# A change to a kernel

A Trainium2 kernel in raw Bass. Each change is traced through the code before it is run; then its result is given, and at the end why.

## The inputs

From the reference program:

~~~python
kernel_name = 'mk_cond_resid_d4_seqx_r8_10d49c'
~~~

The reference program's inputs, by name, type and shape:

~~~text
x: float32 [128, 32, 128]
cond_8: float32 [128, 8]
L0_cond_skill_gate: float32 [8, 128, 512]
L0_cond_skill_up: float32 [8, 128, 512]
L0_cond_skill_down: float32 [8, 512, 128]
L0_cond_shared_gate: float32 [128, 512]
L0_cond_shared_up: float32 [128, 512]
L0_cond_shared_down: float32 [512, 128]
L1_cond_W_base: float32 [128, 128]
L1_cond_b_base: float32 [128]
L1_cond_As: float32 [8, 16, 128]
L1_cond_Bs: float32 [8, 128, 16]
L2_cond_weight: float32 [8, 128, 128]
L2_cond_mask: float32 [128, 128]
L2_cond_bias: float32 [128]
L3_cond_W_up: float32 [8, 256, 128]
L3_cond_b_up: float32 [8, 256]
L3_cond_W_gate: float32 [8, 256, 128]
L3_cond_b_gate: float32 [8, 256]
L3_cond_W_down: float32 [8, 128, 256]
L3_cond_b_down: float32 [8, 128]
~~~

## The kernel

This version passes the check below. Parts that the changes do not touch are left out, as marked.

~~~python
from contextlib import ExitStack
import numpy as np
import concourse.bass as bass
from concourse import mybir
ALU = mybir.AluOpType
ACT = mybir.ActivationFunctionType
AX_X = mybir.AxisListType.X
F32 = mybir.dt.float32
F32R = mybir.dt.float32r
BF16 = mybir.dt.bfloat16
I32 = mybir.dt.int32
POOL = (mybir.EngineType.Pool,)
PE = (mybir.EngineType.PE,)
ACTE = (mybir.EngineType.Activation,)
P = 128
B, S, F = 128, 32, 128
E, I0, I3, R = 8, 512, 256, 16
TOPK, LAYERS = 2, 12
TB = P // S
TB_SHIFT = TB.bit_length() - 1
T0 = (B * TOPK + E * (TB - 1)) // TB
T3 = (B + E * (TB - 1)) // TB
N0, N3 = T0 * TB, T3 * TB
G = 16
NG = B // G
W0 = 3 * I0
W3 = 3 * I3
B3 = 2 * I3 + F
ZC = P // G
SC = S // ZC
LOADC = 4
CREDIT = 2
C_ID, C_U, C_ONE, C_B = 0, 128, 256, 384
# ... lines 34 to 39 left out
C_S = C_Q + TB
C_REP = C_S + 1
C_G = C_REP + P
C_END = C_G + NG
# ... lines 44 to 54 stand in the diff
def reusable(n):
    return n + 1
def constants():
    c = np.zeros((P, C_END), np.float32)
# ... lines 59 to 63 left out
    c[:, C_Q:C_Q + TB] = p[:, None] // S == np.arange(TB)
    c[:, C_S] = p % S
    c[:, C_DESC:C_DESC + E] = E - np.arange(E)
    c[:, C_IOTA:C_IOTA + N0] = np.arange(N0)
    c[:, C_T4:C_T4 + 72] = TB * np.arange(72)
    c[:, C_ZC] = p % ZC
    c[:, C_REP:C_REP + P] = p[:, None] % G == p[None, :] // ZC
    c[:, C_G:C_G + NG] = p[:, None] // G == np.arange(NG)
    for row in range(KY):
        for half in (0, 64):
            c[half + row, C_Y + Y_PART[row // E]] = 1
    return c
def build(nc, consts_d, cond_d, xt_d, w0_d, w1_d, cond_er_d, b1_d, w2_d, mask_d, condt_d, b2_d, w3_d, b3_d, out_d):
    z_d = nc.dram_tensor("layer0_slots", (N0 * S, F), F32, kind="Internal").ap()
    w2_split = nc.dram_tensor("layer2_weight_parts", (3, E, P, F), BF16, kind="Internal").ap()
    b3_split = nc.dram_tensor("layer3_bias_split", (2, P, E * B3 // P), F32, kind="Internal").ap()
    with ExitStack() as ctx:
        def sb(name, shape, dt=F32):
            return ctx.enter_context(nc.sbuf_tensor(name, shape, dt))
        def sem(name):
            return ctx.enter_context(nc.semaphore(name))
        SIZE_A, SIZE_B, SIZE_C, SIZE_D, SIZE_W = 98304, 32768, 16384, 24576, 24576
        SIZE_ALL = SIZE_A + SIZE_B + SIZE_C + SIZE_D + SIZE_W
        sb("arena", [P, SIZE_ALL // 4])
        A = nc.sbuf_base - SIZE_ALL
        RB = A + SIZE_A
        RC = RB + SIZE_B
        RD = RC + SIZE_C
        RW = RD + SIZE_D
        def at(name, offset, shape, dt=F32):
            return nc.alloc_sbuf_tensor_at(name, shape, dt, offset=offset)
        wx = at("expert_weights", A, [P, E, 2, W0], F32R)
        xt = at("x_hi_lo", RB, [P, B, 2, S], F32R)
        xraw = at("x_raw", RC, [P, B, S])
        res = at("residual", RC, [P, B, S])
        ws = at("shared_weights", RD, [P, 2, W0], F32R)
        stage = at("weight_stage", RD + 12288, [P, 2, W0])
        gt = at("gelu_out", RW, [P, 2, 512])
        h = at("hidden", RW + 4096, [P, 2, 512])
        hh = at("hidden_hi", RW + 8192, [P, 2, 512], F32R)
        hl = at("hidden_lo", RW + 12288, [P, 2, 512], F32R)
        xs = at("tile_x", RW + 16384, [P, 2, 2, TB, S], F32R)
        ysb = at("tile_out", RW + 18432, [P, 2, 2, F])
        yres = at("tile_rest", RW + 20480, [P, 2, F])
        cmp_t = at("tile_compare", RW + 20480, [P, E, 72])
        tmp3 = at("slot_tmp3", RW + 16384, [P, 2, N3])
        sel0 = at("slot_onehot0", RW + 22784, [P, N0], BF16)
        sel3 = at("slot_onehot3", RW + 23360, [P, N3], BF16)
        before3 = at("slot_before3", RW + 23680, [P, N3], BF16)
        w2raw = at("w2_raw", RD, [P, E, F])
        w2p = at("w2_parts", RD + 4096, [P, 3, E, F], BF16)
        mask = at("mask", RD + 12288, [P, F])
        w1raw = at("w1_raw", RD + 12800, [P, 3 * F])
        er_raw = at("cond_er_raw", RD + 14336, [P, B])
        yraw = at("cond_t_raw", RD + 14848, [P, B])
        yp = at("cond_t_parts", RD + 15360, [P, 3, B], BF16)
        ysum = at("cond_t_sum", RD + 16128, [P, B])
# ... lines 121 to 127 stand in the diff
        x1 = at("x1", A + 96256, [P, 3, 512])
        x1h = at("x1_hi", A + 102400, [P, 3, 512], F32R)
# ... lines 130 to 139 stand in the diff
        w3raw = at("w3_raw", RD, [P, E // 2, W3])
        RH = A + 32768
        st = at("silu_out", RH, [P, 2, I3])
        h3 = at("hidden3", RH + 2048, [P, 2, I3])
# ... lines 144 to 146 left out
        osb = at("tile_out3", RH + 12288, [P, 4, F])
        yres3 = at("tile_rest3", RH + 14336, [P, 2, F])
        kc = sb("constants", [P, C_END])
        kb = sb("constants_bf16", [P, 4 * P], BF16)
        ident = kc[:, C_ID:C_ID + P]
        ident_b, before, ones, batch = (kb[:, n * P:(n + 1) * P] for n in range(4))
# ... lines 153 to 171 left out
        slot3 = sb("batch_slot3", [1, B], I32)
# ... lines 173 to 177 left out
        w1 = sb("w1_hi_lo", [P, 2, 3 * F], F32R)
        er = sb("cond_er", [P, B])
        ystk = sb("cond_stack", [P, B], BF16)
        b1 = sb("b1", [P, 1])
        b2 = sb("b2", [P, 1])
        ps = ctx.enter_context(nc.psum_tensor("ps", [P, 8, 512], F32))
# ... lines 184 to 195 stand in the diff
        ld_c = sem("ld_constants")
        ld_x = [sem(f"ld_x{i}") for i in range(LOADC)]
        ld_w = [sem(f"ld_stage{i}") for i in range(2)]
        stage_free = sem("stage_free")
# ... lines 200 to 221 left out
        (m_xs, m_gate, m_up, m_gelu, m_mul, m_turn, m_hi, m_lo, m_down, m_rest, m_out) = (
            sem("moe_" + n) for n in ("xs", "gate", "up", "gelu", "mul", "turn", "hi", "lo", "down", "rest", "out"))
        z_done = sem("z_stored")
        z_free = sem("z_free")
# ... lines 226 to 240 stand in the diff
        row_set = sem("out_row_set")
        stored = [sem(f"out_stored{i}") for i in range(4)]
        block = ctx.enter_context(nc.Block())
        @block.sync
        def _(sp):
# ... lines 246 to 250 left out
            sp.dma_start(b2[:, :], b2_d).then_inc(ld_c, 16)
            nb = B // LOADC
# ... lines 253 to 256 left out
            with sp.Fori(0, E // 2) as i:
                for half in range(2):
                    e = 2 * i + half
                    sp.wait_ge(stage_free, e + 1)
                    if half == 1:
                        sp.wait_ge(ws_lo, 1)
                    sp.dma_start(stage[:, 1 - half, :], w0_d[bass.ds(e, 1)].rearrange("a p n -> p (a n)")).then_inc(
                        ld_w[1 - half], 16)
# ... lines 265 to 269 left out
            def store_pair(i):
                sp.wait_ge(m_out, finished(2 * i + 1))
                for half in range(2):
                    sp.dma_start(z_d[bass.ds(2 * P * i + P * half, P), :],
                                 ysb[:, bass.ds(i % 2, 1), half, :].rearrange("p a n -> p (a n)")).then_inc(z_done, 16)
# ... lines 275 to 288 left out
            for done, count in ((w2_split_done, 48), (b3_rows, 32), (y_stk, 1), (er_done, 1), (w1_lo, 1)):
                sp.wait_ge(done, count)
            for half in range(2):
                row = 64 * half
                for parts in (3, 2, 1):
                    sp.dma_start(wstk[row:row + E * parts, :, :],
                                 w2_split[0:parts, :, 64 * half:64 * half + 64].rearrange("k g o t -> (k g) o t")).then_inc(w2_stack, 16)
                    row += E * parts
            with sp.Fori(PREPARED + 2, T0 // 2 - 1) as i:
                store_and_free(i)
            store_pair(T0 // 2 - 1)
            for e in range(E):
# ... lines 301 to 313 stand in the diff
                    sp.wait_ge(stored[k], 16 * (i + 1))
                    sp.sem_inc(out_free, 1)
            for k in range(T3 % 4):
                sp.wait_ge(stored[k], 16 * (T3 // 4 + 1))
        @block.gpsimd
        def _(pool):
            pool.sem_inc(m_up, CREDIT)
            pool.sem_inc(stage_free, CREDIT)
            for g in range(2, NG):
                pool.wait_ge(x_hi, g + 1)
                pool.wait_ge(x_lo, g)
                pool.tensor_tensor(xt[:, g * G:(g + 1) * G, 1, :], xraw[:, g * G:(g + 1) * G, :],
                                   xt[:, g * G:(g + 1) * G, 0, :].bitcast(F32), ALU.subtract).then_inc(x_lo, 1)
            with pool.Fori(0, E // 2) as i:
                for half in range(2):
                    e = 2 * i + half
                    pool.wait_ge(wx_hi, e + 1)
                    pool.tensor_tensor(wx[:, bass.ds(e, 1), 1, :].rearrange("p a n -> p (a n)"), stage[:, 1 - half, :],
                                       wx[:, bass.ds(e, 1), 0, :].rearrange("p a n -> p (a n)").bitcast(F32),
                                       ALU.subtract).then_inc(wx_lo, 1)
# ... lines 334 to 337 left out
            def bring(dst, src, table, i, used, ready):
                _, rows = nc.values_load_multi_w_load_instructions(
                    table[0:1, bass.ds(2 * TB * i, 2 * TB)], engines=POOL, min_val=0, max_val=B - 1,
                    skip_runtime_bounds_check_because="the table holds batches")
                for half in range(2):
                    pool.wait_ge(used, reusable(2 * i + half))
                    for q in range(TB):
                        last = pool.tensor_copy(dst[:, half, :, q, :],
                                                src[:, bass.ds(rows[TB * half + q], 1), :, :].rearrange("p a k s -> p (a k) s"))
                    last.then_inc(ready, 1)
# ... lines 348 to 350 left out
            def gather(n):
                if n >= 3:
                    pool.wait_ge(l_turn, n - 2)
                for k in range(TOPK):
                    pool.indirect_dma_start(gath[:, n % 3, k, :], None, z_rows,
                                            bass.IndirectOffsetOnAxis(ap=idx[:, n, k:k + 1], axis=0)).then_inc(ld_g[n % 3], 16)
            def w3_lo_part(e):
                pool.wait_ge(w3_hi, e + 1)
                pool.tensor_tensor(w3[:, e, 1, :], w3_raw(e), w3[:, e, 0, :].bitcast(F32), ALU.subtract).then_inc(w3_lo[1], 1)
            pool.wait_ge(z_done, 16 * T0)
            for n in range(3):
                gather(n)
            pool.memset(x3s[:, :, :], 0.0).then_inc(x3_clear, 1)
            for g in range(-2, NG + 1):
                if 3 <= g + 4 < NG:
                    gather(g + 4)
                if g + 2 < NG:
                    n = g + 2
                    pool.wait_ge(l_x1h, n + 1)
                    pool.tensor_tensor(x1l[:, n % 3, :], x1[:, n % 3, :], x1h[:, n % 3, :].bitcast(F32), ALU.subtract).then_inc(l_x1l, 1)
                if 0 <= g + 1 < NG:
# ... lines 372 to 381 stand in the diff
            def store(i, k, last=False):
                t = 4 * i + k
                pool.wait_ge(e_out, finished(t))
                pool.wait_ge(row_set, t + 1)
                if not last:
                    pool.wait_ge(out_free, t + 2)
                    pool.tensor_copy(row_now[:, (k + 1) % 4:(k + 1) % 4 + 1], row3[:, bass.ds(t + 1, 1)]).then_inc(row_set, 1)
                pool.indirect_dma_start(out_d.rearrange("b s f -> (b s) f"),
                                        bass.IndirectOffsetOnAxis(ap=row_now[:, k:k + 1], axis=0),
# ... lines 391 to 396 left out
            store(T3 // 4, 1, last=True)
        @block.scalar
        def _(act):
# ... lines 400 to 404 left out
            for g in range(NG):
                if g == 2:
                    act.wait_ge(ld_w[0], 16)
                    act.copy(ws[:, 0, :], stage[:, 0, :]).then_inc(ws_hi, 1)
                act.wait_ge(ld_x[g * LOADC // NG], 16)
                act.copy(xt[:, g * G:(g + 1) * G, 0, :], xraw[:, g * G:(g + 1) * G, :]).then_inc(x_hi, 1)
            def sh_gelu_chunk(n, c):
                act.wait_ge(sh_gate, n + 1)
                act.wait_ge(sh_mul, reusable(n))
                act.activation(gt[:, c % 2, :], bank(2 * (c % 2)), ACT.Gelu_apprx_tanh).then_inc(sh_gelu, 1)
            def sh_hi_chunk(n, c):
                act.wait_ge(sh_mul, finished(n))
                act.wait_ge(sh_down, reusable(n))
                act.copy(hh[:, c % 2, :], h[:, c % 2, :]).then_inc(sh_hi, 1)
            def expert_hi(e, buf, count):
                act.wait_ge(ld_w[buf], 16 * count)
                act.copy(wx[:, bass.ds(e, 1), 0, :].rearrange("p a n -> p (a n)"), stage[:, buf, :]).then_inc(wx_hi, 1)
            def sh_act(g, last, e, buf, count):
                for c in range(4):
                    if not (last and c == 3):
# ... lines 425 to 434 left out
            def gelu(t, par):
                act.wait_ge(m_gate, t + 1)
                act.wait_ge(m_mul, reusable(t))
                act.activation(gt[:, par, :], bank(2 * par), ACT.Gelu_apprx_tanh).then_inc(m_gelu, 1)
            def hi(t, par):
                act.wait_ge(m_turn, finished(t))
                act.wait_ge(m_down, reusable(t))
                act.copy(hh[:, par, :], bank(4 + par)).then_inc(m_hi, 1)
            def rest(t, par):
                act.wait_ge(m_down, finished(t))
                act.wait_ge(m_out, reusable(t))
                act.copy(yres[:, par, :], ps[:, 6 + par, F:2 * F]).then_inc(m_rest, 1)
# ... lines 447 to 449 left out
            with act.Fori(0, T0 // 2 - 1) as i:
                for par in range(2):
                    gelu(2 * i + 2 + par, par)
                    hi(2 * i + 1 + par, 1 - par)
                    rest(2 * i + par, par)
            hi(T0 - 1, 1)
            rest(T0 - 2, 0)
            rest(T0 - 1, 1)
            act.activation(sc[:, 7:8], kc[:, 0:1], ACT.Silu)
# ... lines 459 to 476 stand in the diff
                    slot3[0:1, n * G:(n + 1) * G], engines=ACTE, min_val=0, max_val=N3 - 1,
                    skip_runtime_bounds_check_because="the table holds slots")
                return slots
            def w3_hi_part(e):
# ... lines 481 to 488 stand in the diff
                    mix_first(g + 3)
                if 0 <= g + 2 < NG:
                    n = g + 2
# ... lines 492 to 494 left out
                    act.copy(x1h[:, n % 3, :], x1[:, n % 3, :]).then_inc(l_x1h, 1)
                if 0 <= g + 1 < NG:
                    n = g + 1
                    act.wait_ge(l_hs, n + 1)
# ... lines 499 to 522 stand in the diff
                act.wait_ge(e_in, t + 1)
                act.wait_ge(e_mul, reusable(t))
                act.activation(st[:, par, :], bank(par, I3), ACT.Silu).then_inc(e_silu, 1)
            def hi3(t, par):
                act.wait_ge(e_turn, finished(t))
                act.wait_ge(e_down, reusable(t))
                act.copy(h3h[:, par, :], bank(2 + par, I3)).then_inc(e_hi, 1)
            def rest3(t, k):
# ... lines 531 to 537 stand in the diff
            silu(1, 1)
            hi3(0, 0)
            with act.Fori(0, (T3 - 2) // 4) as i:
# ... lines 541 to 549 left out
        def _(dve):
# ... lines 551 to 562 left out
            dve.tensor_copy(ident_r[:, 0:P], ident).then_inc(consts_done, 1)
            dve.tensor_scalar(ident_r[:, P:2 * P], ident, 0.0, None, ALU.mult).then_inc(consts_done, 1)
            dve.tensor_copy(ident_r[:, 2 * P:3 * P], ident).then_inc(consts_done, 1)
# ... lines 566 to 571 left out
            step(dve.scalar_tensor_tensor(out=rt[:, 3, :], in0=oh[:, 0, :], scalar=-3.0e38, in1=cond[:, :],
                                          op0=ALU.mult, op1=ALU.add))
# ... lines 574 to 578 left out
            dve.tensor_tensor(pair[:, 0:E], oh[:, 0, :], oh[:, 1, :], ALU.add).then_inc(pair_done, 1)
# ... lines 580 to 582 left out
            dve.tensor_tensor(ws[:, 1, :], stage[:, 0, :], ws[:, 0, :].bitcast(F32), ALU.subtract).then_inc(ws_lo, 1)
            for g in range(2):
                dve.wait_ge(x_hi, g + 1)
                dve.tensor_tensor(xt[:, g * G:(g + 1) * G, 1, :], xraw[:, g * G:(g + 1) * G, :],
                                  xt[:, g * G:(g + 1) * G, 0, :].bitcast(F32), ALU.subtract).then_inc(x_lo, 1)
# ... lines 588 to 606 left out
            def route_slots():
# ... lines 608 to 613 left out
                dve.scalar_tensor_tensor(out=sel0[:, :], in0=iota, scalar=pos[:, 1:2], in1=sel0[:, :],
                                         op0=ALU.is_equal, op1=ALU.add).then_inc(sel_done, 1)
# ... lines 616 to 641 left out
            def route_tables():
# ... lines 643 to 656 left out
                dve.tensor_scalar(idx[:, :, :], expanded[:, 0], float(ZC), kc[:, C_ZC:C_ZC + 1], ALU.mult, ALU.add).then_inc(tables, 3)
            def sh_mul_chunk(n, c):
# ... lines 659 to 661 left out
                dve.tensor_tensor(h[:, c % 2, :], gt[:, c % 2, :], bank(2 * (c % 2) + 1), ALU.mult).then_inc(sh_mul, 1)
            def sh_lo_chunk(n, c):
                dve.wait_ge(sh_hi, n + 1)
                dve.tensor_tensor(hl[:, c % 2, :], h[:, c % 2, :], hh[:, c % 2, :].bitcast(F32), ALU.subtract).then_inc(sh_lo, 1)
            def sh_result(g):
                dve.wait_ge(sh_down, finished(4 * g + 3))
                cols = res[:, g * G:(g + 1) * G, :].rearrange("p b s -> p (b s)")
                dve.tensor_tensor(cols, bank(4 + g % 2), xraw[:, g * G:(g + 1) * G, :].rearrange("p b s -> p (b s)"),
                                  ALU.add).then_inc(sh_out, 1)
# ... lines 671 to 683 left out
            def mul(t, par):
# ... lines 685 to 687 left out
                dve.tensor_tensor(h[:, par, :], gt[:, par, :], bank(2 * par + 1), ALU.mult).then_inc(m_mul, 1)
            def lo(t, par):
                dve.wait_ge(m_hi, t + 1)
                dve.tensor_tensor(hl[:, par, :], bank(4 + par), hh[:, par, :].bitcast(F32), ALU.subtract).then_inc(m_lo, 1)
            def result(i, par):
                t = 2 * i + par
                dve.wait_ge(m_rest, finished(t))
                dve.tensor_tensor(ysb[:, bass.ds(i % 2, 1), par, :].rearrange("p a n -> p (a n)"), yres[:, par, :],
                                  bank(6 + par, F), ALU.add).then_inc(m_out, 1)
# ... lines 697 to 701 left out
            def w1_parts():
# ... lines 703 to 705 left out
                dve.tensor_tensor(w1[:, 1, :], w1raw[:, :], w1[:, 0, :].bitcast(F32), ALU.subtract).then_inc(w1_lo, 1)
# ... lines 707 to 721 left out
            def y_stack():
                late_step(dve.tensor_scalar(ysum[:, :], yp[:, 0, :], kc[:, C_Y:C_Y + 1], None, ALU.mult))
                late_step(dve.scalar_tensor_tensor(out=ysum[:, :], in0=yp[:, 1, :], scalar=kc[:, C_Y + 1:C_Y + 2], in1=ysum[:, :],
                                                   op0=ALU.mult, op1=ALU.add))
                dve.scalar_tensor_tensor(out=ystk[:, :], in0=yp[:, 2, :], scalar=kc[:, C_Y + 2:C_Y + 3], in1=ysum[:, :],
                                         op0=ALU.mult, op1=ALU.add).then_inc(y_stk, 1)
                dve.tensor_copy(b3h[:, :], b3raw[:, :]).then_inc(b3_hi, 1)
                dve.wait_ge(b3_hi, 1)
                dve.tensor_tensor(b3l[:, :], b3raw[:, :], b3h[:, :].bitcast(F32), ALU.subtract).then_inc(b3_lo, 1)
# ... lines 731 to 759 left out
            def mix(n):
                dve.wait_ge(mix1, n + 1)
                dve.scalar_tensor_tensor(out=gath[:, n % 3, 0, :], in0=gath[:, n % 3, 1, :], scalar=wtx[:, n, 1:2],
                                         in1=gath[:, n % 3, 0, :], op0=ALU.mult, op1=ALU.add).then_inc(mix2, 1)
            def cols(g):
                return res[:, g * G:(g + 1) * G, :].rearrange("p b s -> p (b s)").rearrange("p (m s) -> p s m", s=SC)
            def grp(ap):
# ... lines 767 to 792 stand in the diff
                    mix(g + 3)
                if 0 <= g + 2 < NG:
                    n = g + 2
                    dve.wait_ge(l_turn, n + 1)
                    if n >= 3:
                        dve.wait_ge(l_x1l, n - 2)
# ... lines 799 to 805 stand in the diff
                    if n >= 1:
                        dve.wait_ge(l_hsl, n)
                    dve.tensor_tensor(by_batch(hs[:, :]), by_batch(bank(1)),
                                      er[:, None, n * G:(n + 1) * G].unsqueeze(3).to_broadcast([P, SC, G, ZC]), ALU.mult).then_inc(l_hs, 1)
                if 0 <= g < NG:
# ... lines 811 to 824 stand in the diff
                        dve.tensor_copy(w3[:, e, 0, :], w3_raw(e)).then_inc(w3_hi, 1)
                for e in W3_STEP.get(g, ()):
                    if e % 2 == 0:
                        w3_lo_part(e)
            def mul3(t, par):
                dve.wait_ge(e_silu, t + 1)
                dve.wait_ge(e_turn, reusable(t))
                dve.tensor_tensor(h3[:, par, :], st[:, par, :], ps[:, par, I3:2 * I3], ALU.mult).then_inc(e_mul, 1)
            def lo3(t, par):
                dve.wait_ge(e_hi, t + 1)
                dve.tensor_tensor(h3l[:, par, :], bank(2 + par, I3), h3h[:, par, :].bitcast(F32), ALU.subtract).then_inc(e_lo, 1)
            def x3_lo_part(t, k):
                dve.wait_ge(e_xhi, t + 1)
                dve.tensor_tensor(xs3[:, k, 1, :].rearrange("p (q s) -> p q s", s=S), x3s[:, bass.ds(t * TB, TB), :],
                                  xs3[:, k, 0, :].rearrange("p (q s) -> p q s", s=S).bitcast(F32), ALU.subtract).then_inc(e_xlo, 1)
            def result3(t, k):
                dve.wait_ge(e_rest, t + 1)
                dve.tensor_tensor(osb[:, k, :], yres3[:, k % 2, :], bank(4 + k, F), ALU.add).then_inc(e_out, 1)
# ... lines 843 to 859 left out
        def _(pe):
            for s in (sh_down, m_turn, m_down, e_turn, e_down):
                pe.sem_inc(s, CREDIT)
            def split_product(out, w, m, start=True, stop=True):
                for n, (a, b) in enumerate(((0, 0), (0, 1), (1, 0))):
                    last = pe.matmul(out, w[a], m[b], start=start and n == 0, stop=stop and n == 2)
                return last
            pe.wait_ge(pair_done, 2)
            pe.wait_ge(route, 1)
            pe.matmul(ps[:, 7, 0:2 * E], before, pair[:, :], start=True, stop=True)
            pe.matmul(ps[:, 7, 2 * E:4 * E], ones, pair[:, :], start=True, stop=True).then_inc(rank_done, 1)
# ... lines 871 to 879 left out
            def sh_down_(g, par, n, c):
# ... lines 881 to 884 left out
                split_product(bank(4 + par), w, (hh[:, c % 2, :], hl[:, c % 2, :]), start=c == 0, stop=c == 3).then_inc(sh_down, 1)
# ... lines 886 to 906 left out
            pe.matmul(ps[:, 6, 2 * N3:3 * N3], ones, before3[:, :], start=True, stop=True).then_inc(slots_done, 1)
# ... lines 908 to 914 left out
            def both_products(out, x, w, e, inner, start, last_stop):
                halves = out.rearrange("p (k n) -> p k n", k=2)
                for c in range(inner // P):
                    down = w[:, bass.ds(e, 1), :, 2 * inner + c * P:2 * inner + (c + 1) * P].rearrange("p a k n -> p (a k) n")
                    for n, v in enumerate(x):
                        last = pe.matmul(halves, v[:, c * P:(c + 1) * P], down, start=start and c == 0 and n == 0,
                                         stop=last_stop and c == inner // P - 1 and n == 1, skip_group_check=True)
                return last
            def weights(w, e, k, a, b):
                return w[:, bass.ds(e, 1), k, a:b].rearrange("p a n -> p (a n)")
            def gate_up(t, par, e):
# ... lines 926 to 928 left out
                for what, sem_ in ((0, m_gate), (1, m_up)):
                    w = [weights(wx, e, k, what * I0, (what + 1) * I0) for k in range(2)]
                    split_product(bank(2 * par + what), x, w).then_inc(sem_, 1)
            def turn(t, par):
                pe.wait_ge(m_mul, finished(t))
                pe.wait_ge(m_lo, reusable(t))
                for c in range(4):
                    last = pe.transpose(bank(4 + par)[:, c * P:(c + 1) * P], h[:, par, c * P:(c + 1) * P], ident)
                last.then_inc(m_turn, 1)
            def down(t, par, e):
                pe.wait_ge(m_lo, finished(t))
                pe.wait_ge(m_out, reusable(t))
                both_products(bank(6 + par, 2 * F), (hh[:, par, :], hl[:, par, :]), wx, e, I0, True, True).then_inc(m_down, 1)
# ... lines 942 to 947 left out
            turn(0, 0)
            with pe.Fori(0, T0 // 2 - 1) as i:
                e = experts(expert0, 2 * i, 4)
                for par in range(2):
                    gate_up(2 * i + 2 + par, par, e[2 + par])
                    turn(2 * i + 1 + par, 1 - par)
                    down(2 * i + par, par, e[par])
            e0, e1 = experts(expert0, T0 - 2, 2)
            turn(T0 - 1, 1)
# ... lines 957 to 998 stand in the diff
                if g + 2 < NG:
                    n = g + 2
                    pe.wait_ge(mix2, n + 1)
                    if n >= 1:
                        pe.wait_ge(l_x1, n)
                    for s in range(SC):
# ... lines 1005 to 1037 stand in the diff
                x = [xs3[:, k, n, :] for n in range(2)]
                for n in range(2):
                    pe.matmul(bank(4 + k, 2 * F), x[n], ident_r[:, n * P:(n + 2) * P], start=n == 0, stop=False,
                              skip_group_check=True)
                w = [weights(w3, e, n, 0, 2 * I3) for n in range(2)]
                split_product(bank(k % 2), x, w, stop=False)
                pe.matmul(bank(k % 2), ones_r[:, :], b3[:, bass.ds(e, 1), :].rearrange("p a n -> p (a n)"),
                          start=False, stop=True).then_inc(e_in, 1)
            def turn3(t, par):
                pe.wait_ge(e_mul, finished(t))
                pe.wait_ge(e_lo, reusable(t))
                for c in range(2):
                    last = pe.transpose(bank(2 + par)[:, c * P:(c + 1) * P], h3[:, par, c * P:(c + 1) * P], ident)
                last.then_inc(e_turn, 1)
            def down3(t, k, e):
                pe.wait_ge(e_lo, finished(t))
                both_products(bank(4 + k, 2 * F), (h3h[:, k % 2, :], h3l[:, k % 2, :]), w3, e, I3, False, False)
                pe.matmul(bank(4 + k, F), ones_r[:, :], b3d[:, bass.ds(e, 1), :].rearrange("p a n -> p (a n)"),
                          start=False, stop=True, skip_group_check=True).then_inc(e_down, 1)
            for lo_done in w3_lo:
# ... lines 1058 to 1075 left out
def kernel(**inputs):
# ... lines 1077 to 1086 left out
    w3 = _np.stack([mlp(u.T, g.T, d.T, I3) for u, g, d in zip(v["L3_cond_W_up"], v["L3_cond_W_gate"], v["L3_cond_W_down"])])
# ... lines 1088 to 1090 left out
    rows[:, 0:KY] = _np.tile(cond.T, (KY // E, 1))
# ... lines 1092 to 1114 left out
~~~

## The check

Each version is built for the chip and then run in the instruction-level simulator with its race detector on. The run must end, and the outputs must be finite and agree with the reference within bounds. A version can fail by a data race, a semaphore race, a deadlock, NaN or inf, wrong values, a read of memory that it has not written, or a refusal by the build. The simulator fills memory that was never written with NaN and refuses most reads of bytes that still belong to an earlier tile.

## Change 1, to the kernel above

~~~diff
--- before.py
+++ after.py
@@ -44,11 +44,8 @@
 W_PART = (0, 1, 2, 0, 1, 0)
 Y_PART = (0, 0, 0, 1, 1, 2)
 KY = E * len(W_PART)
-QB = B // 4
-OB = 512 // QB
+OB = 512 // B
 FILLS = F // OB
-U = 2 * TB
-NU = B // U
 PREP_FIRST, PREPARED = 24, 29
 def finished(n):
     return n + 1 + CREDIT
@@ -121,7 +118,7 @@
         b3raw = at("b3_raw", RD + 16896, [P, E * B3 // P])
         b3h = at("b3_hi", RD + 17408, [P, E * B3 // P], F32R)
         b3l = at("b3_lo", RD + 17920, [P, E * B3 // P], F32R)
-        wbot = [at(f"w_bot{i}", A + 32768 * i, [P, QB, 2, F], F32R) for i in range(2)]
+        wbot = at("w_bot", A, [P, B, F])
         wstk = at("w2_stack", RD, [64 + KY, F // 2, F], BF16)
         gath = at("gathered", A + 81920, [P, 3, TOPK, SC * F])
         hs = at("adapter_h", A + 94208, [P, 512])
@@ -130,10 +127,9 @@
         x1l = at("x1_lo", A + 108544, [P, 3, 512], F32R)
         hsh = at("adapter_hi", A + 114688, [P, 2, 512], F32R)
         hsl = at("adapter_lo", A + 118784, [P, 2, 512], F32R)
-        x2hl = at("x2_hi_lo", A + 122880, [P, 2, G, 2, S], F32R)
+        tok = at("layer2_tokens", A + 122880, [P, 2, 4, P])
         x3s = at("x3_slots", RW, [P, N3 + 2 * TB, S])
-        tok = at("layer2_tokens", RW + 20480, [P, 2, 2, P])
-        x3u = at("x3_unit", RD + 18432, [P, 4, U, S])
+        x3g = at("x3_group", RD + 16384, [P, 3, G, S])
         w3 = at("w3_hi_lo", A + 65536, [P, E, 2, W3], F32R)
         b3 = at("b3_up_gate", A, [2, E, 2 * I3], F32R)
         b3d = at("b3_down", A + 114688, [2, E, F], F32R)
@@ -184,12 +180,7 @@
         def bank(n, width=512):
             return ps[:, n, 0:width]
         def gen_out(n):
-            return F // 2 * (n % 2) + OB * (n % FILLS // 2)
-        def gen_bank(n):
-            return (6, 2, 4)[n // 2 % 3 if n < FILLS else 0] + n % 2
-        def gen_slot(n, k):
-            return wbot[n // FILLS % 2][:, :, k, gen_out(n):gen_out(n) + OB].rearrange("p b o -> p o b")
-        STEP_FILLS = {-1: range(8, 12), 0: range(12, 16), 3: range(16, 20), 4: range(20, 24), 5: range(24, 28), 6: range(28, 32)}
+            return F // 2 * (n % 2) + OB * (n // 2)
         W3_STEP = {1: (0,), 2: (1,), NG - 2: (2,), NG - 1: (3,), NG: (4, 5, 6, 7)}
         def w3_raw(e):
             return w3[:, e, 1, :].bitcast(F32) if e < E // 2 else w3raw[:, e - E // 2, :]
@@ -226,15 +217,14 @@
         w2_parts, w2_split_done, w2_stack = (sem("w2_" + n) for n in ("parts", "split", "stack"))
         w1_hi, w1_lo = sem("w1_hi"), sem("w1_lo")
         y_stk, er_done = sem("y_stack"), sem("er_done")
-        gen_mm, gen_hi, gen_lo = sem("gen_mm"), sem("gen_hi"), sem("gen_lo")
-        x2_hi, x2_lo = sem("x2_hi"), sem("x2_lo")
+        gen_mm, gen_act, gen_dve = sem("gen_mm"), sem("gen_act"), sem("gen_dve")
         x3_clear = sem("x3_slots_cleared")
         mix1, mix2 = sem("mix1"), sem("mix2")
         (l_turn, l_x1, l_x1h, l_x1l, l_a, l_hs, l_hsh, l_hsl, l_o, l_x2) = (
             sem("l1_" + n) for n in ("turn", "x1", "x1h", "x1l", "a", "hs", "hsh", "hsl", "o", "x2"))
         b3_hi, b3_lo, b3_rows = sem("b3_hi"), sem("b3_lo"), sem("b3_rows")
         w3_hi, w3_lo = sem("w3_hi"), [sem("w3_lo_even"), sem("w3_lo_odd")]
-        q_mm, q_rest, q_tok, q_turn, q_x3u, q_x3 = (sem("l2_" + n) for n in ("mm", "rest", "tok", "turn", "x3_unit", "x3"))
+        q_mm, q_tok, q_turn, q_x3g, q_x3 = (sem("l2_" + n) for n in ("mm", "tok", "turn", "x3_group", "x3"))
         (e_xhi, e_xlo, e_in, e_silu, e_mul, e_turn, e_hi, e_lo, e_down, e_rest, e_out) = (
             sem("l3_" + n) for n in ("x_hi", "x_lo", "in", "silu", "mul", "turn", "hi", "lo", "down", "rest", "out"))
         out_free = sem("out_free")
@@ -301,13 +291,13 @@
                 if e == 2:
                     sp.wait_ge(l_turn, NG)
                 if e == E // 2:
-                    sp.wait_ge(gen_mm, 4 * FILLS)
+                    sp.wait_ge(gen_mm, FILLS)
                 sp.dma_start(w3_raw(e), w3_d[e]).then_inc(ld_w3[e], 16)
             rows = b3_split.rearrange("k p n -> k (p n)")
             up_gate = E * 2 * I3
             sp.wait_ge(l_x2, NG)
             sp.dma_start(b3d[:, :, :].rearrange("p a b -> p (a b)").bitcast(F32), rows[:, up_gate:]).then_inc(b3_rows, 16)
-            sp.wait_ge(q_mm, 3 * NU // 4)
+            sp.wait_ge(q_mm, NG // 4)
             sp.dma_start(b3[:, :, :].rearrange("p a b -> p (a b)").bitcast(F32), rows[:, :up_gate]).then_inc(b3_rows, 16)
             with sp.Fori(0, T3 // 4) as i:
                 for k in range(4):
@@ -372,10 +362,6 @@
                     n = g + 1
                     pool.wait_ge(l_hsh, n + 1)
                     pool.tensor_tensor(hsl[:, n % 2, :], hs[:, :], hsh[:, n % 2, :].bitcast(F32), ALU.subtract).then_inc(l_hsl, 1)
-                if 0 <= g < NG:
-                    pool.wait_ge(x2_hi, g + 1)
-                    pool.tensor_tensor(x2hl[:, g % 2, :, 1, :], res[:, g * G:(g + 1) * G, :],
-                                       x2hl[:, g % 2, :, 0, :].bitcast(F32), ALU.subtract).then_inc(x2_lo, 1)
                 for e in W3_STEP.get(g, ()):
                     if e % 2 == 1:
                         w3_lo_part(e)
@@ -459,18 +445,10 @@
             def mix_first(n):
                 act.wait_ge(ld_g[n % 3], 16 * TOPK * (n // 3 + 1))
                 act.activation(gath[:, n % 3, 0, :], gath[:, n % 3, 0, :], ACT.Copy, scale=wtx[:, n, 0:1]).then_inc(mix1, 1)
-            def gen_hi_part(n):
-                act.wait_ge(gen_mm, n + 1)
-                act.copy(gen_slot(n, 0), bank(gen_bank(n)).rearrange("p (o b) -> p o b", o=OB)).then_inc(gen_hi, 1)
-            def rest2_part(u):
-                act.wait_ge(q_mm, u + 1)
-                if u >= 2:
-                    act.wait_ge(q_turn, u - 1)
-                act.copy(tok[:, u % 2, :, :], bank(4 + u % 2).rearrange("p (t k o) -> p t k o", t=2, k=2)[:, :, 1, :]).then_inc(q_rest, 1)
-            def place(u, slots):
-                act.wait_ge(q_x3u, u + 1)
-                for j in range(U):
-                    last = act.copy(x3s[:, bass.ds(slots[j], 1), :].rearrange("p a s -> p (a s)"), x3u[:, u % 4, j, :])
+            def place(n, slots):
+                act.wait_ge(q_x3g, n + 1)
+                for j in range(G):
+                    last = act.copy(x3s[:, bass.ds(slots[j], 1), :].rearrange("p a s -> p (a s)"), x3g[:, n % 3, j, :])
                 last.then_inc(q_x3, 1)
             def slots_of(n):
                 _, slots = nc.values_load_multi_w_load_instructions(
@@ -481,8 +459,10 @@
                 act.wait_ge(ld_w3[e], 16)
                 act.copy(w3[:, e, 0, :], w3_raw(e)).then_inc(w3_hi, 1)
             act.wait_ge(tables, 4)
-            for n in range(FILLS):
-                gen_hi_part(n)
+            for n in range(0, FILLS, 2):
+                act.wait_ge(gen_mm, n + 1)
+                act.copy(wbot[:, :, gen_out(n):gen_out(n) + OB].rearrange("p b o -> p o b"),
+                         bank(n % 8).rearrange("p (o b) -> p o b", o=OB)).then_inc(gen_act, 1)
             mix_first(0)
             for g in range(-2, NG + 2):
                 if g + 3 < NG:
@@ -499,24 +479,15 @@
                     if n >= 2:
                         act.wait_ge(l_o, n - 1)
                     act.copy(hsh[:, n % 2, :], hs[:, :]).then_inc(l_hsh, 1)
-                if 0 <= g < NG:
-                    act.wait_ge(l_x2, g + 1)
-                    act.copy(x2hl[:, g % 2, :, 0, :], res[:, g * G:(g + 1) * G, :]).then_inc(x2_hi, 1)
-                fills = STEP_FILLS.get(g, ())
-                for half in range(2):
-                    for n in fills[2 * half:2 * half + 2]:
-                        gen_hi_part(n)
-                    if 1 <= g <= NG:
-                        rest2_part(2 * g - 2 + half)
                 for e in W3_STEP.get(g, ()):
                     if e < E // 2:
+                        if e >= 2:
+                            act.wait_ge(l_turn, NG)
                         w3_hi_part(e)
                 if g == 2:
                     act.wait_ge(x3_clear, 1)
                 if g >= 2:
-                    slots = slots_of(g - 2)
-                    place(2 * g - 4, slots)
-                    place(2 * g - 3, slots[U:])
+                    place(g - 2, slots_of(g - 2))
             def x3_hi_part(t, k):
                 act.copy(xs3[:, k, 0, :].rearrange("p (q s) -> p q s", s=S), x3s[:, bass.ds(t * TB, TB), :]).then_inc(e_xhi, 1)
             def silu(t, par):
@@ -531,7 +502,7 @@
                 act.wait_ge(e_down, finished(t))
                 act.wait_ge(e_out, reusable(t))
                 act.copy(yres3[:, k % 2, :], ps[:, 4 + k, F:2 * F]).then_inc(e_rest, 1)
-            act.wait_ge(q_x3, NU)
+            act.wait_ge(q_x3, NG)
             for t in range(4):
                 x3_hi_part(t, t)
             silu(0, 0)
@@ -767,26 +738,25 @@
                 return ap.rearrange("p (s m) -> p s m", s=SC)
             def by_batch(ap):
                 return ap.rearrange("p (s b c) -> p s b c", s=SC, c=ZC)
-            def gen_lo_part(n):
-                dve.wait_ge(gen_hi, n + 1)
-                dve.tensor_tensor(gen_slot(n, 1), bank(gen_bank(n)).rearrange("p (o b) -> p o b", o=OB),
-                                  gen_slot(n, 0).bitcast(F32), ALU.subtract).then_inc(gen_lo, 1)
-            def tok_part(u):
-                dve.wait_ge(q_rest, u + 1)
-                dve.tensor_tensor(tok[:, u % 2, :, :], tok[:, u % 2, :, :],
-                                  bank(4 + u % 2).rearrange("p (t k o) -> p t k o", t=2, k=2)[:, :, 0, :], ALU.add).then_inc(q_tok, 1)
-            def x3_part(u):
-                dve.wait_ge(q_turn, u + 1)
-                if u >= 4:
-                    dve.wait_ge(q_x3, u - 3)
-                dve.scalar_tensor_tensor(out=x3u[:, u % 4, :, :], in0=bank(3, U * S).rearrange("p (b s) -> p b s", s=S),
-                                         scalar=b2[:, 0:1], in1=res[:, u * U:(u + 1) * U, :],
-                                         op0=ALU.add, op1=ALU.add).then_inc(q_x3u, 1)
+            def tok_part(n):
+                dve.wait_ge(q_mm, n + 1)
+                if n >= 2:
+                    dve.wait_ge(q_turn, n - 1)
+                dve.tensor_copy(tok[:, n % 2, :, :].rearrange("p t o -> p (t o)"), bank(4 + n % 2)).then_inc(q_tok, 1)
+            def x3_part(n):
+                dve.wait_ge(q_turn, n + 1)
+                if n >= 3:
+                    dve.wait_ge(q_x3, n - 2)
+                dve.scalar_tensor_tensor(out=x3g[:, n % 3, :, :], in0=bank(3).rearrange("p (b s) -> p b s", s=S),
+                                         scalar=b2[:, 0:1], in1=res[:, n * G:(n + 1) * G, :],
+                                         op0=ALU.add, op1=ALU.add).then_inc(q_x3g, 1)
             def w3_lo_part(e):
                 dve.wait_ge(w3_hi, e + 1)
                 dve.tensor_tensor(w3[:, e, 1, :], w3_raw(e), w3[:, e, 0, :].bitcast(F32), ALU.subtract).then_inc(w3_lo[0], 1)
-            for n in range(FILLS):
-                gen_lo_part(n)
+            for n in range(1, FILLS, 2):
+                dve.wait_ge(gen_mm, n + 1)
+                dve.tensor_copy(wbot[:, :, gen_out(n):gen_out(n) + OB].rearrange("p b o -> p o b"),
+                                bank(n % 8).rearrange("p (o b) -> p o b", o=OB)).then_inc(gen_dve, 1)
             mix(0)
             for g in range(-2, NG + 2):
                 if g + 3 < NG:
@@ -799,7 +769,7 @@
                         dve.wait_ge(l_x2, n - 2)
                     dve.tensor_tensor(grp(x1[:, n % 3, :]), grp(bank(0)), cols(n), ALU.add).then_inc(l_x1, 1)
                 if g >= 2:
-                    x3_part(2 * g - 3)
+                    x3_part(g - 2)
                 if 0 <= g + 1 < NG:
                     n = g + 1
                     dve.wait_ge(l_a, n + 1)
@@ -811,14 +781,8 @@
                     dve.wait_ge(l_o, g + 1)
                     dve.scalar_tensor_tensor(out=cols(g), in0=grp(bank(2)), scalar=b1[:, 0:1], in1=grp(x1[:, g % 3, :]),
                                              op0=ALU.add, op1=ALU.add).then_inc(l_x2, 1)
-                fills = STEP_FILLS.get(g, ())
-                for half in range(2):
-                    for n in fills[2 * half:2 * half + 2]:
-                        gen_lo_part(n)
-                    if 1 <= g <= NG:
-                        tok_part(2 * g - 2 + half)
                 if 1 <= g <= NG:
-                    x3_part(2 * g - 2)
+                    tok_part(g - 1)
                 for e in W3_STEP.get(g, ()):
                     if e >= E // 2:
                         dve.wait_ge(ld_w3[e], 16)
@@ -957,42 +921,37 @@
             down(T0 - 2, 0, e0)
             down(T0 - 1, 1, e1)
             pe.wait_ge(m_out, finished(T0 - 1))
-            def gen_pair(n):
-                if n >= FILLS:
-                    pe.wait_ge(gen_lo, n)
-                elif n >= 6:
-                    pe.wait_ge(gen_lo, n - 4)
-                b0 = n // FILLS * QB
+            pe.wait_ge(w2_stack, 16 * 2 * 3)
+            pe.wait_ge(y_stk, 1)
+            for n in range(0, FILLS, 2):
+                if n >= 8:
+                    pe.wait_ge(gen_act, n // 2 - 3)
+                    pe.wait_ge(gen_dve, n // 2 - 3)
                 for k in range(OB):
                     for half in range(2):
                         row = 64 * half
-                        last = pe.matmul(ps[:, gen_bank(n + half), k * QB:(k + 1) * QB],
-                                         wstk[row:row + KY, OB * (n % FILLS // 2) + k, :],
-                                         ystk[row:row + KY, b0:b0 + QB], start=True, stop=True)
+                        last = pe.matmul(ps[:, (n + half) % 8, k * B:(k + 1) * B], wstk[row:row + KY, gen_out(n) + k, :],
+                                         ystk[row:row + KY, :], start=True, stop=True)
                 last.then_inc(gen_mm, 2)
-            def unit(u):
-                if u >= 2:
-                    pe.wait_ge(q_tok, u - 1)
-                for j in range(U):
-                    b = u * U + j
+            def layer2(n):
+                pe.wait_ge(l_x2, n + 1)
+                if n >= 2:
+                    pe.wait_ge(q_tok, n - 1)
+                for j in range(G):
+                    b = n * G + j
                     q = j % TB
-                    out = ps[q * S:(q + 1) * S, 4 + u % 2, j // TB * 2 * F:(j // TB + 1) * 2 * F]
-                    for k in range(2):
-                        last = pe.matmul(out, x2hl[:, b // G % 2, b % G, k, :].bitcast(F32),
-                                         wbot[b // QB % 2][:, b % QB, :, :].rearrange("p k o -> p (k o)").bitcast(F32),
-                                         start=k == 0, stop=k == 1)
+                    last = pe.matmul(ps[q * S:(q + 1) * S, 4 + n % 2, j // TB * F:(j // TB + 1) * F], res[:, b, :], wbot[:, b, :],
+                                     start=True, stop=True)
                 last.then_inc(q_mm, 1)
-            def turn_unit(u):
-                pe.wait_ge(q_tok, u + 1)
-                if u >= 1:
-                    pe.wait_ge(q_x3u, u)
-                for t in range(2):
-                    last = pe.transpose(bank(3)[:, t * P:(t + 1) * P], tok[:, u % 2, t, :], ident)
+            def turn_layer2(n):
+                pe.wait_ge(q_tok, n + 1)
+                if n >= 1:
+                    pe.wait_ge(q_x3g, n)
+                for t in range(4):
+                    last = pe.transpose(bank(3)[:, t * P:(t + 1) * P], tok[:, n % 2, t, :], ident)
                 last.then_inc(q_turn, 1)
-            pe.wait_ge(w2_stack, 16 * 2 * 3)
-            pe.wait_ge(y_stk, 1)
-            for n in range(0, FILLS, 2):
-                gen_pair(n)
+            pe.wait_ge(gen_act, FILLS // 2)
+            pe.wait_ge(gen_dve, FILLS // 2)
             pe.wait_ge(w1_lo, 1)
             A_, WB, BB = ([w1[:, k, n * F:(n + 1) * F] for k in range(2)] for n in range(3))
             for g in range(-2, NG + 2):
@@ -1005,33 +964,21 @@
                         last = pe.transpose(bank(0)[:, s * P:(s + 1) * P], gath[:, n % 3, 0, s * F:(s + 1) * F], ident)
                     last.then_inc(l_turn, 1)
                 if g >= 2:
-                    turn_unit(2 * g - 3)
+                    turn_layer2(g - 2)
                 if 0 <= g + 1 < NG:
                     n = g + 1
                     pe.wait_ge(l_x1l, n + 1)
                     if n >= 1:
                         pe.wait_ge(l_hs, n)
                     split_product(bank(1), A_, (x1h[:, n % 3, :], x1l[:, n % 3, :])).then_inc(l_a, 1)
-                if g == 0:
-                    pe.wait_ge(gen_lo, FILLS)
                 if 0 <= g < NG:
                     if g >= 1:
                         pe.wait_ge(l_x2, g)
                     split_product(bank(2), WB, (x1h[:, g % 3, :], x1l[:, g % 3, :]), stop=False)
                     pe.wait_ge(l_hsl, g + 1)
                     split_product(bank(2), BB, (hsh[:, g % 2, :], hsl[:, g % 2, :]), start=False).then_inc(l_o, 1)
-                fills = STEP_FILLS.get(g, ())
-                for half in range(2):
-                    if fills:
-                        gen_pair(fills[2 * half])
-                    if 1 <= g <= NG:
-                        if half == 0:
-                            pe.wait_ge(x2_lo, g)
-                            if (g - 1) % 2 == 0:
-                                pe.wait_ge(gen_lo, FILLS * ((g - 1) // 2 + 1))
-                        unit(2 * g - 2 + half)
                 if 1 <= g <= NG:
-                    turn_unit(2 * g - 2)
+                    layer2(g - 1)
             def gate_up3(t, k, e):
                 pe.wait_ge(e_xlo, t + 1)
                 pe.wait_ge(e_mul, reusable(t))
~~~

### Trace

1. The diff, hunk by hunk.
 - Constants: `OB = 512 // B` gives 4 and `FILLS` becomes 32; `QB`, `U`, `NU` go.
 - Buffers: `wbot` is one F32 tensor at A; `x2hl` goes; `tok` moves to A+122880; `x3g` at RD+16384 replaces `x3u`.
 - Helpers: `gen_out` changes; `gen_bank`, `gen_slot`, `STEP_FILLS` go.
 - Semaphores: `gen_act`/`gen_dve` replace `gen_hi`/`gen_lo`; `x2_hi`, `x2_lo`, `q_rest` go; `q_x3u` becomes `q_x3g`.
 - Sync: thresholds `FILLS` and `NG // 4`.
 - Pool: the `x2hl` subtraction goes.
 - Scalar: even fills; `rest2_part` and x2 copies go; a wait on `l_turn` is added before expert copies 2 and 3; `place` per group of 16.
 - Vector: odd fills, `tok_part`, `x3_part` per group.
 - Tensor: all fills before the loop, `layer2`, `turn_layer2`.

2. Shapes of the fills. For even n, `gen_out(n)+k` is 4*(n//2)+k, from 0 to 63 at n=30, inside the 64 columns of `wstk`. Odd n gives 64 to 127 for the destination. Each bank holds 4 x 128 = 512 floats, one bank. Source and destination of each copy are [P,4,128]. In bounds.

3. Can a fill overwrite a bank still being read? At n=8, PE waits for `gen_act` and `gen_dve` >= 1, so banks 0 and 1 are read. At n=30 it waits for 12: the even fill 22 and odd fill 23, which used banks 6 and 7, are done. `gen_mm` rises by 2, so scalar's n+1 and vector's n+1 are both met by the same pair. The Trainium skill's TensorE page says matmuls finish in program order, so the increment on the last one covers both halves. The first pass over the banks follows `pe.wait_ge(m_out, finished(T0 - 1))`, and the loop follows 16 and 16. Closed.

4. Space. `wbot` is 128*128*4 = 65536 bytes, A to A+65536, where `w3` begins. `wx` was there; its last reads are PE's before that `m_out` wait. `tok` is 4096 bytes, ending at A+126976, below RC at A+131072. `x3g` is 3*16*32*4 = 6144 bytes, ending at RD+22528. It covers `b3h` and `b3l`, whose DMA out is covered by sync's `b3_rows` wait before the `w2_stack` loads, then PE, then vector through `gen_mm`. It starts where `wstk` ends, RD+16384. Closed.

5. Is `b3`, at A, loaded over live `wbot`? It takes 8*512*4 = 16384 bytes, batches 0 to 31. `q_mm >= 2` means `layer2(0)` and `layer2(1)`, batches 0 to 31. `w3raw` over `wstk` waits for `gen_mm >= 32`, every fill. Both are exact.

6. Layer 2 loop. `layer2(0)` runs at g=1 after `l_x2 >= 1`. `layer2(2)` waits for `q_tok >= 1` before reusing bank 4. `turn_layer2(0)` at g=2 waits for `q_tok >= 1`, set by vector at g=1. `x3_part(0)` at g=2 waits for `q_turn >= 1`. `tok_part(2)` waits for `q_turn >= 1`. `x3_part(3)` waits for `q_x3 >= 1`, so the slot of `x3g[:, 0]` was placed at scalar's g=2. At g=9, `turn_layer2(7)`, `x3_part(7)` and `place(7)` close the chain and `q_x3` reaches 8 = `NG`. Every wait points at an earlier or matching trip, so no cycle shows. Operands are F32 on both sides, each product a lone start/stop.

7. Removed waits. The old scalar queue did `rest2_part` at g=8 and vector's `tok_part` waited for `q_rest`. What did that order besides `tok`? At g=7 scalar runs `w3_hi_part(3)`, which increments `w3_hi`. At g=8 vector runs `dve.tensor_copy(w3[:, e, 0, :], w3_raw(e)).then_inc(w3_hi, 1)` for e=4 to 7. The same semaphore is raised by two engines, and pool's e=3 part waits `pool.wait_ge(w3_hi, e + 1)`, that is 4.

8. Formerly vector's `tok_part(14)` at g=8 needed `q_rest >= 15`, raised by scalar at g=8 after its copy of expert 3; the PSUM page gives ScalarE a strict FIFO queue. So the count of 4 was always scalar's.

9. Vector's waits now, up to its e=4 copy at g=8. `x3_part(6)` needs `q_turn >= 7` and `q_x3 >= 4`, the latter from `place(3)` at scalar's g=5. `tok_part(7)` needs `q_mm >= 8`, which needs `l_x2 >= 8`, from vector's own g=7. That step needs `l_o >= 8`, hence `l_hsl >= 8`, hence `hsh` for n=7, which scalar issues at g=6. At g=6 vector's `w3_lo_part(2)` needs `w3_hi >= 3`, scalar's expert 2 at g=6. None reaches scalar's expert 3 copy at g=7.

10. Does the load close it? Vector waits for `ld_w3[4]`. Sync issues it after `gen_mm >= 32` and after issuing loads 2 and 3; it does not wait for scalar's copy of 3. The new `act.wait_ge(l_turn, NG)` holds scalar, not vector. The lines between `dve.wait_ge(ld_w3[e], 16)` and the copy are contiguous in the listing, so no wait on `w3_hi` stands there.

11. Hence with `w3_hi` at 3, either scalar's expert 3 or vector's expert 4 can bring it to 4. Pool could then subtract `w3[:, 3, 0, :]` before scalar wrote it. The likely schedule has scalar first, so values may well be right, but the order is not enforced.

12. Forecast: the fills, space and layer 2 pipeline hold. The lost `q_rest` chain leaves two unordered increments of `w3_hi` able to meet pool's wait for 4; a semaphore race is met first, with the data race on expert 3's high part as its consequence.

Verdict before the run: it fails with a semaphore race (chance of passing: 27 in 100).

### Result

The version failed with a semaphore race.

~~~text
SemaphoreRace: DVE (I-3023) increments semaphore 184:w3_hi from 4 to 5 and is not ordered after Pool (I-556)'s wait for it >= 4, which can be met by Activation (I-1715) (incremented it to 4) and also by this update: on hardware the wait may pass after either.
~~~

## Trying a fix

Steps 7 and 11 found it: DVE's 4-to-5 increment of `w3_hi` is expert 4's copy, Pool's wait for 4 is expert 3's, and Activation's increment to 4 is expert 3's copy. A wait for `e` makes DVE's copy follow that increment.

~~~diff
--- before.py
+++ after.py
@@ -787,4 +787,5 @@
                     if e >= E // 2:
                         dve.wait_ge(ld_w3[e], 16)
+                        dve.wait_ge(w3_hi, e)
                         dve.tensor_copy(w3[:, e, 0, :], w3_raw(e)).then_inc(w3_hi, 1)
                 for e in W3_STEP.get(g, ()):
~~~

The wait for 4 puts expert 4's increment after the four scalar ones that Pool's wait counts; experts 5 to 7 wait only for DVE's own earlier ones. Scalar's expert 3 copy at g=7 needs `l_turn`, load 3 and `place(4)`, all supplied before DVE's g=8 copies, so no cycle forms. No count or space changes. The remaining risk is another order that the removed x2 and `q_rest` waits gave, hidden by this first message. Chance of passing: 85 in 100.

The patched version passed the check.

The pass confirms that vector's expert 4 copy, held until `w3_hi` reaches 4, follows scalar's four increments and closes no cycle in the simulator; the patched version was not run on a chip. The patch cures the fault. It gives up the overlap of that copy, and of what follows it in vector's in-order queue, with scalar's expert 3 copy. For experts 5 to 7 the added wait is met by vector's own earlier increments, so it orders nothing new between engines.

## Why change 1 failed

The settled rule decides the case: an increment that a wait for at least a count did not count is safe when it is ordered after the wait, or after the increments that the wait counted. Before the change `tok_part(14)` gave the second order, through `q_rest` as step 8 traces.

A chip could be harmed: the overview page of the Trainium skill says that engines run in parallel and synchronise only through semaphores, so pool could subtract `w3[:, 3, 0, :]` before scalar wrote it. Not run on a chip.

The trace in hindsight. The forecast before the run was right, and by the real cause. Steps 7 to 9 decided it: the lost `q_rest` wait, 15 for `tok_part(14)`, and the trace of vector's remaining waits at g=8, which stop at scalar's g=6. Recounted, these hold, and so do the thresholds 12, 16 and 2. Step 4 rests partly on the store of `b3h` and `b3l`, which is left out. The result fits step 11's likely schedule: scalar did come first in the run. The data race on expert 3's high part, which step 12 names as a consequence, was not reported; in the patched version scalar's four increments come before any of vector's, so a count of 4 includes expert 3's copy.

To carry over. When a change deletes a handshake between two engines, check each semaphore both of them increment: the deleted wait may have been the only thing that fixed whose increments make up another engine's count.
